# A change to a kernel

A Trainium2 kernel in raw Bass. Each change is traced through the code before it is run; then its result is given, and at the end why.

## The inputs

The reference program's inputs, by name, type and shape:

~~~text
x: float32 [4, 512, 128]
ctx_1024: float32 [4, 77, 128]
L0_xattn_Wq: float32 [128, 128]
L0_xattn_bq: float32 [128]
L0_xattn_Wk: float32 [128, 128]
L0_xattn_bk: float32 [128]
L0_xattn_Wv: float32 [128, 128]
L0_xattn_bv: float32 [128]
L0_xattn_Wo: float32 [128, 128]
L0_xattn_bo: float32 [128]
L0_ffn_w_router: float32 [8, 128]
L0_ffn_Wg: float32 [8, 256, 128]
L0_ffn_Wu: float32 [8, 256, 128]
L0_ffn_Wd: float32 [8, 128, 256]
L0_ffn_sg: float32 [256, 128]
L0_ffn_su: float32 [256, 128]
L0_ffn_sd: float32 [128, 256]
L1_attn_W_qkv: float32 [384, 128]
L1_xattn_ln_media_w: float32 [128]
L1_xattn_ln_media_b: float32 [128]
L1_xattn_ln_lat_w: float32 [128]
L1_xattn_ln_lat_b: float32 [128]
L1_xattn_Wq: float32 [128, 1024]
L1_xattn_bq: float32 [1024]
L1_xattn_Wkv: float32 [128, 2048]
L1_xattn_bkv: float32 [2048]
L1_xattn_Wout: float32 [1024, 128]
L1_xattn_bout: float32 [128]
L1_ffn_cn_w1: float32 [128, 128]
L1_ffn_cn_b1: float32 [128]
L1_ffn_cn_w2: float32 [128, 64]
L1_ffn_cn_b2: float32 [64]
L1_ffn_cn_w3: float32 [64, 32]
L1_ffn_cn_b3: float32 [32]
L1_ffn_cn_w4: float32 [32, 1]
L1_ffn_cn_b4: float32 [1]
L1_ffn_gc_w1: float32 [128, 64]
L1_ffn_gc_b1: float32 [64]
L1_ffn_gc_w2: float32 [64, 32]
L1_ffn_gc_b2: float32 [32]
L1_ffn_gc_w3: float32 [32, 1]
L1_ffn_gc_b3: float32 [1]
L1_ffn_adaptive_range: float32 [1]
~~~

## The kernel

This version passes the check below. Parts that the changes do not touch are left out, as marked.

~~~python
from contextlib import ExitStack
import concourse.bass as bass
from concourse import mybir
F32 = mybir.dt.float32
F32R = mybir.dt.float32r
U32 = mybir.dt.uint32
ACT = mybir.ActivationFunctionType
ALU = mybir.AluOpType
AX = mybir.AxisListType
P = 128
B, S, D = 4, 512, 128
NT = S // P
TILES = B * NT
CK = 77
NH = 16
DH = D // NH
# ... lines 17 to 22 stand in the diff
KB = (KEYS + P - 1) // P
E, HID = 8, 256
EXPERTS = E + 1
HB = HID // P
CYCLES = 3
CHUNKS = (NH * CK + P - 1) // P
HG = 4
HPG = NH // HG
# ... lines 31 to 89 left out
        for kind, b in between0(tt):
# ... lines 91 to 106 left out
def lane_v_tasks():
# ... lines 108 to 111 left out
        for kind, b in between0(tt):
# ... lines 113 to 120 left out
    t += [("kv", 0), ("kv", 1)] + [("oD", 0, h) for h in range(2)]
# ... lines 122 to 125 left out
            t += [("twist", c, b)]
    t += [("back", b) for b in range(B - 2, B)]
    return {key: n for n, key in enumerate(t)}
# ... lines 129 to 134 stand in the diff
NORM_STEPS = {(p, slot): (i, b) for p, b in LAT_STEPS.items() for i, slot in enumerate((1, 3, 4, 6))}
def step_tasks(p):
    t = {}
    if p + 2 < PAIRS:
        t[0], t[3], t[5] = [("Q", p + 2)], [("K", p + 2)], [("Kt", p + 2)]
# ... lines 140 to 157 stand in the diff
    if p in LAT_STEPS:
        t.setdefault(9, []).append(("latT", LAT_STEPS[p]))
    return t
def splits(tasks, slot):
    now = [(key, 0) for key in tasks.get(slot, []) if key[0] in ("Q", "K", "Kt")]
    return ([(key, 1) for key in tasks.get(slot - 1, []) if key[0] in ("Q", "K")] + now
            + [(key, 1) for key, _ in now if key[0] == "Kt"])
# ... lines 165 to 171 stand in the diff
        for slot in range(SLOTS):
            t += step_tasks(p).get(slot, [])
    return {key: n for n, key in enumerate(t + EPILOGUE)}
PJ = proj_tasks()
def decoder(nc, x, ctx, wq0, bq0, wk0, bk0, wv0, bv0, wo0, bo0, w_router, w_g, w_u, w_d, s_g, s_u, s_d, w_qkv,
# ... lines 177 to 179 left out
    with es:
        def sb(name, shape, dt=F32):
            return es.enter_context(nc.sbuf_tensor(name, shape, dt))
        def sem(name):
            return es.enter_context(nc.semaphore(name))
# ... lines 185 to 192 left out
        BIG = sb("BIG", [P, 6656])
# ... lines 194 to 203 left out
        ident = sb("ident", [P, P])
# ... lines 205 to 251 left out
        KVB = sb("KVB", [P, B, D + NH])
        qa_at = (nc.sbuf_base + 31) // 32 * 32
        QA = [[sb(f"QA{r}{h}", [P, S], F32R) for h in range(2)] for r in range(3)]
        KA = [[sb(f"KA{r}{h}", [P, KEYS_PAD], F32R) for h in range(2)] for r in range(3)]
        QB = [[sb(f"QB{r}{h}", [P, S], F32R) for h in range(2)] for r in range(3)]
        KBt = [[sb(f"KB{r}{h}", [P, KEYS_PAD], F32R) for h in range(2)] for r in range(3)]
        mxm = sb("mxm", [P, 2, 2, NT])
# ... lines 259 to 269 stand in the diff
            return nc.alloc_sbuf_tensor_at(name, shape, F32R, offset=at)
        UPHI = over("UPHI", reg_at, [P, 2, EXPERTS * HB, P])
        UPLO = over("UPLO", vxa_at, [P, 2, EXPERTS * HB, P])
        XHI = over("XHI", reg_at + 4 * (6400 - 2 * S), [P, 2, S])
        XLO = over("XLO", xt_at, [P, B, S])
        WQHI, WQLO = over("WQHI", big_at + 4 * 5184, [P, INNER]), over("WQLO", wq1_at, [P, INNER])
        MEDHI, MEDLO = over("MEDHI", big_at + 4 * 6208, [P, B, KEYS_PAD - S]), over("MEDLO", medt_at, [P, B, KEYS_PAD - S])
        WKVHI, WKVLO = over("WKVHI", big_at + 4 * 3072, [P, 2 * INNER]), over("WKVLO", reg_at + 4 * (6400 - 2 * INNER), [P, 2 * INNER])
        LATHI, LATLO = over("LATHI", x_odd_at, [P, B, S]), over("LATLO", xt_at, [P, B, S])
        DG = Y[:].rearrange("p b t d -> p b (t d)")
        RBv = BIG[:, 0:2048].rearrange("p (b n) -> p b n", b=B)
        EX = BIG[:, 2048:6144].rearrange("p (r t n) -> p r t n", r=2, t=NT)
        GX = REG[:, 0:1024].rearrange("p (r n) -> p r n", r=2)
        SM = BIG[:, 0:2 * NH * CK].rearrange("p (r n) -> p r n", r=2)
# ... lines 284 to 286 left out
        ctxn = vflat[0:CK, 3 * NW + 2048 + 2 * B * CK:3 * NW + 2048 + 2 * B * CK + B * D].rearrange("p (b d) -> p b d", b=B)
        KBD = nc.alloc_sbuf_tensor_at("KBD", [P, B, HPG, CK], F32, offset=qa_at)
        VBD = nc.alloc_sbuf_tensor_at("VBD", [P, CHUNKS, B, 3 * (DH + 1)], F32, offset=qa_at + 4 * B * HPG * CK)
        bv1b = BIG[:, 5120:5120 + NHP * P].rearrange("p (c n) -> p c n", c=NHP)
        C0, C0T = Y, XT
        SG = BIG[:, 0:2048].rearrange("p (r n) -> p r n", r=4)
        HX = BIG[:, 2048:5120].rearrange("p (r k n) -> p r k n", r=3, k=HB)
        QD = X_EVEN[:].rearrange("p (b t) n -> p b t n", b=B)
        KD = Y
        VXv = vflat[:, 3 * NW:3 * NW + B * NT * (D + 1)].rearrange("p (b t n) -> p b t n", b=B, t=NT)
        SQ = vflat[:, 3 * NW + B * NT * (D + 1):3 * NW + B * NT * (D + 1) + 2 * NT * D].rearrange("p (a t n) -> p a t n", a=2, t=NT)
        NSQ = 2 * NT * NH
        sums_at = 3 * NW + B * NT * (D + 1) + 2 * NT * D
        SSQ = [vflat[:, sums_at + NSQ * b:sums_at + NSQ * b + NSQ] for b in range(B - 1)] + [BIG[:, 6520:6520 + NSQ]]
# ... lines 301 to 307 stand in the diff
        H1 = BIG[:, 0:2048].rearrange("p (b n) -> p b n", b=B)
        H2 = BIG[:, 2048:4096].rearrange("p (b n) -> p b n", b=B)
        H3 = BIG[:, 4096:6144].rearrange("p (b n) -> p b n", b=B)
        TH = REG[:, 0:2048].rearrange("p (b n) -> p b n", b=B)
        CP = REG[:, 2048:4096].rearrange("p (b n) -> p b n", b=B)
        PS = es.enter_context(nc.psum_tensor("PS", [P, 8, 512], F32))
        def bank_a(n):
            return PS[:, 4 + n % 2, :]
        def bank_v(n):
            return PS[:, 6 + n % 2, :]
        x_in = [sem(f"x_in{b}") for b in range(B)]
        ctx_in, w0_in, moe_in, qkv_in, perc_in, cn_in, wkv_in = (sem(n) for n in ("ctx_in", "w0_in", "moe_in", "qkv_in", "perc_in", "cn_in", "wkv_in"))
        consts = sem("consts")
        a_full, a_free, v_full, v_free = (sem(n) for n in ("a_full", "a_free", "v_full", "v_free"))
        var_ready, rstd_ready, x_ready = sem("var_ready"), sem("rstd_ready"), sem("x_ready")
        dve_seq, act_seq = sem("dve_seq"), sem("act_seq")
        sq_ready, ss_ready, rn_ready, diag_ready = (sem(n) for n in ("sq_ready", "ss_ready", "rn_ready", "diag_ready"))
        dots_ready, sim_ready, exp_ready = sem("dots_ready"), sem("sim_ready"), sem("exp_ready")
        xr_ready = sem("xr_ready")
        wide_hi, wide_lo, lathi_ready, latlo_ready, med_ready = (sem(n) for n in ("wide_hi", "wide_lo", "lathi_ready", "latlo_ready", "med_ready"))
        uphi_ready, uplo_ready, xhi_ready, xlo_ready = (sem(n) for n in ("uphi_ready", "uplo_ready", "xhi_ready", "xlo_ready"))
        vbd_in, bv1_ready, setup_done = (sem(n) for n in ("vbd_in", "bv1_ready", "setup_done"))
        s0_ready, s0_sub, p0_ready = (sem(n) for n in ("s0_ready", "s0_sub", "p0_ready"))
        dl_ready, etop_ready = sem("dl_ready"), sem("etop_ready")
        g_ready, u_ready, silu_ready, h_ready = (sem(n) for n in ("g_ready", "u_ready", "silu_ready", "h_ready"))
        vx_ones, sqq_ready, ssq_ready, lnorm_ready, pow_ready, qkn_ready, spe_ready, sp_ready, kvb_ready = (
            sem(n) for n in ("vx_ones", "sqq_ready", "ssq_ready", "lnorm_ready", "pow_ready", "qkn_ready", "spe_ready", "sp_ready", "kvb_ready"))
        pj_full, pj_free, hi_ready, twin_ready = (sem(n) for n in ("pj_full", "pj_free", "hi_ready", "twin_ready"))
# ... lines 336 to 341 stand in the diff
        WIDE = ([(wq1s[:, 512 * n:512 * n + 512], WQHI[:, 512 * n:512 * n + 512], WQLO[:, 512 * n:512 * n + 512]) for n in range(2)]
                + [(MEDT[:], MEDHI[:], MEDLO[:])]
# ... lines 344 to 353 stand in the diff
                sp.dma_start(XS["0"][:, NT * b:NT * b + NT, :], x[b].rearrange("(t p) d -> p t d", p=P)).then_inc(x_in[b], 16)
            sp.dma_start(ctx_sb[:], ctx.rearrange("b k d -> k b d")).then_inc(ctx_in, 16)
# ... lines 356 to 372 left out
            sp.dma_start(b1s[:, 1, :], bkv1[:, 0:NHP]).then_inc(perc_in, 16)
            sp.dma_start(b1s[:, 2, :], bkv1[:, NHP:2 * NHP]).then_inc(perc_in, 16)
# ... lines 375 to 387 left out
            sp.wait_ge(v_free, LV["v0",] + 1)
# ... lines 389 to 393 left out
            for p in range(PAIRS):
                r = p % 3
                sp.wait_ge(pj_free, PJ["c", p] + 1)
# ... lines 397 to 405 left out
        def _(pool):
            pool.memset(ident[:], 0.0).then_inc(consts, 1)
# ... lines 408 to 421 left out
            pool.affine_select(out=hmask[:], in_=hmask[:], compare_op=ALU.is_ge, fill=0.0, base=0,
                               pattern=[[-DH, NH]], channel_multiplier=1).then_inc(consts, 1)
            pool.wait_ge(consts, 15)
            pool.affine_select(out=hmask[:], in_=hmask[:], compare_op=ALU.is_ge, fill=0.0, base=DH - 1,
                               pattern=[[DH, NH]], channel_multiplier=-1).then_inc(consts, 1)
# ... lines 427 to 431 left out
            def settled(ins):
                setup[0] += 1
                ins.then_inc(setup_done, 1)
                pool.wait_ge(setup_done, setup[0])
# ... lines 436 to 461 left out
            pool.wait_ge(v_free, LV["cb0",] + 1)
            def residual0(b):
                pool.wait_ge(a_full, LA["xT", "B", b] + 1)
                pool.tensor_tensor(xtile("A", b), xtile("A", b), CB0[:].unsqueeze(1).broadcast_to([P, NT, D]), ALU.add).then_inc(xr_ready, 1)
            for b in range(B - 1):
                residual0(b)
            def split_x(b):
                pool.wait_ge(xhi_ready, b + 1)
                pool.wait_ge(v_full, LV["router", b] + 1)
# ... lines 471 to 494 left out
            def invert(b):
                pool.wait_ge(ssq_ready, b + 1)
                pool.tensor_tensor(SSQ[b], SSQ[b], half_neg[:, 0:1].broadcast_to([P, NSQ]), ALU.pow).then_inc(pow_ready, 1)
# ... lines 498 to 509 left out
            rstd(("D", 0))
            rstd(("lat", 0))
            split_lat(0)
# ... lines 513 to 519 stand in the diff
                for h in range(2):
                    own, other = slice(DW * h, DW * h + DW), slice(DW * (1 - h), DW * (1 - h) + DW)
                    pool.wait_ge(hi_ready, 6 * p + {"Q": 0, "K": 2, "Kt": 4}[kind] + h + 1)
                    if kind == "Q":
                        dst, src = QB[r][h][own, :], QA[r][h][own, :]
                    elif kind == "K":
                        dst, src = KA[r][h][other, 0:S], KA[r][h][own, 0:S]
                    else:
                        dst, src = KA[r][h][other, S:KEYS_PAD], KA[r][h][own, S:KEYS_PAD]
                    pool.tensor_copy(dst, src.bitcast(F32)).then_inc(twin_ready, 1)
                    pool.wait_ge(twin_ready, 6 * p + {"Q": 0, "K": 2, "Kt": 4}[kind] + h + 1)
            def residual1(b):
                pool.wait_ge(x_ready, LN["lat", b] + 1)
                pool.tensor_tensor(xtile("D", b), xtile("D", b), CB1[:].unsqueeze(1).broadcast_to([P, NT, D]), ALU.add).then_inc(xr_ready, 1)
                pool.wait_ge(xr_ready, B + b + 1)
            def rstd_alone(key):
                rstd(key)
                pool.wait_ge(rstd_ready, LN[key] + 1)
# ... lines 538 to 546 stand in the diff
                for slot in range(SLOTS):
                    for key in step_tasks(p).get(slot, []):
                        if key[0] in ("Q", "K", "Kt"):
                            twins(key)
                    if p in LAT_STEPS:
                        if slot == 1:
                            rstd_alone(("D", LAT_STEPS[p]))
                        elif slot == 4:
                            rstd_alone(("lat", LAT_STEPS[p]))
                        elif slot == 8:
# ... lines 557 to 567 left out
        def _(act):
# ... lines 569 to 596 left out
            def exp0(tt):
                act.wait_ge(s0_sub, tt + 1)
                act.activation(SM[:, tt % 2, :], SM[:, tt % 2, :], ACT.Exp, scale=SCALE_N).then_inc(p0_ready, 1)
            def exp_top(b):
                act.wait_ge(dl_ready, b + 1)
                act.activation(etop[:, b, :], dl[:, b, :], ACT.Exp).then_inc(etop_ready, 1)
# ... lines 603 to 615 left out
            for tt in range(TILES):
                if tt >= 2:
                    act.wait_ge(v_full, LV["pv0", tt - 2] + 1)
# ... lines 619 to 663 left out
            for n in range(B * EXPERTS * HB):
# ... lines 665 to 667 left out
                act.activation(SG[:, n % 4, :], PS[:, n % 2, :], ACT.Silu).then_inc(silu_ready, 1)
# ... lines 669 to 678 left out
                if n == HB * EXPERTS + 2:
                    act.wait_ge(v_full, LV["cb1",] + 1)
# ... lines 681 to 688 left out
            def soft_exp(b):
                act.wait_ge(qkn_ready, b + 1)
                act.activation(QD[:, b], QD[:, b], ACT.Exp).then_inc(spe_ready, 1)
                act.activation(KD[:, b], KD[:, b], ACT.Exp).then_inc(spe_ready, 1)
            def soft_ln(b):
                act.wait_ge(spe_ready, 2 * b + 2)
                act.activation(QD[:, b], QD[:, b], ACT.Ln, bias=ones[:, 0:1])
                act.activation(KD[:, b], KD[:, b], ACT.Ln, bias=ones[:, 0:1]).then_inc(sp_ready, 1)
            def latents(b):
# ... lines 698 to 703 stand in the diff
                soft_ln(b)
            last = B - 1
            evac(("qT", 0), QTD[:, 0, :])
            evac(("qT", 1), QTD[:, 1, :])
            act.wait_ge(v_full, LV["down", B - 1, E] + 1)
# ... lines 709 to 714 left out
            act.activation(SSQ[last], SSQ[last], ACT.Ln, scale=LN_SCALE).then_inc(act_seq, 1)
            act.wait_ge(act_seq, 1)
            act.activation(SSQ[last], SSQ[last], ACT.Exp, scale=-0.5, bias=lnb[:]).then_inc(lnorm_ready, 1)
# ... lines 718 to 720 left out
            def hi(key, h):
                kind, p = key
                r, hp = p % 3, p % NHP
                n = PJ[key]
                own = slice(DW * h, DW * h + DW)
                act.wait_ge(pj_full, n + 1)
                if p >= 3 and kind == "Q" and h == 0:
                    act.wait_ge(sw_ready, SLOTS * (p - 2))
                if kind == "Q":
                    dst, width, bias = QA[r][h][own, :], S, b1s[own, 0, hp:hp + 1]
                elif kind == "K":
                    dst, width, bias = KA[r][h][own, 0:S], S, b1s[own, 1, hp:hp + 1]
                else:
                    dst, width, bias = KA[r][h][own, S:KEYS_PAD], KEYS_PAD - S, b1s[own, 1, hp:hp + 1]
                act.activation(dst, PS[own, 6 + n % 2, 0:width], ACT.Identity, bias=bias).then_inc(hi_ready, 1)
# ... lines 736 to 741 stand in the diff
                        hi(key, h)
                elif key[0] == "soft":
# ... lines 744 to 747 left out
                elif key[0] == "qT":
                    evac(key, QTD[:, key[1], :])
            for p in range(STEPS):
                tasks = step_tasks(p)
                for slot in range(SLOTS):
                    g = SLOTS * p + slot
                    j = slot % KB
                    rows = min(P, KEYS - P * j)
                    act.wait_ge(sw_ready, g + 1)
                    if g >= 4:
                        act.wait_ge(pv_ready, g - 3)
# ... lines 759 to 766 stand in the diff
            act.wait_ge(cn_in, N_CN)
            global_layers = ((gact1[:], 64, ACT.Gelu, 1.0 / S, gnb[0:64, 0:1]), (gact2[:], 32, ACT.Gelu, 1.0, gnb[0:32, 1:2]),
# ... lines 769 to 771 left out
            for c, group, layer in [(c, group, layer) for c in range(CYCLES) for group in coupling_groups(c) for layer in range(4)]:
                dst, func, scale, bias = layers[layer]
                for b in group:
# ... lines 775 to 778 left out
                    evac(("cn", c, layer, b), dst[:, b, :], func=func, scale=scale, bias=bias)
                if c == 0 and layer < 3:
                    if layer == 2:
                        act.wait_ge(coef_ready, 1)
                    gdst, rows, func, scale, bias = global_layers[layer]
                    evac(("gn", layer), gdst, rows=rows, cols=B, func=func, scale=scale, bias=bias)
        @block.vector
        def _(dve):
            count = [0]
            def link(ins):
                count[0] += 1
                ins.then_inc(dve_seq, 1)
                dve.wait_ge(dve_seq, count[0])
# ... lines 792 to 815 left out
            for b in range(B):
                dve.wait_ge(rn_ready, b + 1)
                dve.tensor_tensor(DG[:, b, :].rearrange("p (t n) -> p t n", t=NT), ident[:].unsqueeze(1).broadcast_to([P, NT, P]),
                                  rn[:, NT * b:NT * b + NT].unsqueeze(2).broadcast_to([P, NT, P]), ALU.mult).then_inc(diag_ready, 1)
            def sims(b):
                for j in range(NT):
# ... lines 822 to 826 left out
                    if b >= 2:
                        dve.wait_ge(v_full, LV["oA", b - 2] + 1)
                    dve.tensor_tensor(EX[:, b % 2, j, :], PS[:, j, :], GX[:, n % 2, :], ALU.mult).then_inc(sim_ready, 1)
            def out_a(b):
# ... lines 831 to 834 left out
                dve.wait_ge(v_full, n + 1)
# ... lines 836 to 842 left out
            def context0():
                n = LV["k0",]
                dve.wait_ge(v_full, n + 1)
# ... lines 846 to 851 left out
                dve.wait_ge(v_full, n + 1)
                dve.tensor_copy(v0x[:, :, :, 0:DH], bank_v(n)[0:CK, :].rearrange("p (b h d) -> p b h d", b=B, h=NH)).then_inc(v_free, 1)
                n = LV["cb0",]
                dve.wait_ge(v_full, n + 1)
# ... lines 856 to 868 left out
            def max_sub(tt):
# ... lines 870 to 876 left out
                dve.tensor_tensor(SM[:, r, :].rearrange("p (a h k) -> p a h k", a=HG, h=HPG), scores,
                                  top0.unsqueeze(3).broadcast_to([P, HG, HPG, CK]), ALU.subtract).then_inc(s0_sub, 1)
            def y_b(b):
                n = LV["yB", b]
                dve.wait_ge(v_full, n + 1)
# ... lines 882 to 885 left out
            def divide0(tt):
                b, t = divmod(tt, NT)
                n = LV["pv0", tt]
                dve.wait_ge(v_full, n + 1)
                o = bank_v(n)[:, 0:NH * (DH + 1)].rearrange("p (h d) -> p h d", h=NH)
                link(dve.reciprocal(r0[:, tt % 2, :], o[:, :, DH]))
                dve.tensor_tensor(C0[:, b, t, :].rearrange("p (h d) -> p h d", h=NH), o[:, :, 0:DH],
                                  r0[:, tt % 2, :].unsqueeze(2).broadcast_to([P, NH, DH]), ALU.mult).then_inc(v_free, 1)
            def route(b):
                n = LV["router", b]
                dve.wait_ge(v_full, n + 1)
# ... lines 897 to 926 left out
                    norm_apply(("B", tt // NT - 1), Y[:, tt // NT - 1], xtile("B", tt // NT - 1))
# ... lines 928 to 936 left out
            def gate(n):
# ... lines 938 to 940 left out
                if e_all >= 3:
                    dve.wait_ge(v_full, LV["down", (e_all - 3) // EXPERTS, (e_all - 3) % EXPERTS] + 1)
                dve.tensor_tensor(HX[:, e_all % 3, k, :], PS[:, 2 + n % 2, :], SG[:, n % 4, :], ALU.mult).then_inc(h_ready, 1)
# ... lines 944 to 956 left out
            def accumulate(e_all):
                b, e = divmod(e_all, EXPERTS)
                n = LV["down", b, e]
                dve.wait_ge(v_full, n + 1)
# ... lines 961 to 977 left out
            for e_all in range(B * EXPERTS):
# ... lines 979 to 986 left out
                if e_all == 0:
                    norm_apply(("B", B - 1), Y[:, B - 1], xtile("B", B - 1))
                    combine(B - 2)
                    dve.wait_ge(perc_in, N_PERC)
                    dve.tensor_copy(bv1b, b1s[:, 2, :].unsqueeze(2).broadcast_to([P, NHP, P])).then_inc(bv1_ready, 1)
# ... lines 992 to 994 left out
                if e_all == BIAS_ROW:
                    n = LV["cb1",]
                    dve.wait_ge(v_full, n + 1)
                    dve.tensor_tensor(CB1[:], bank_v(n)[:, 0:D], bout1s[:], ALU.add).then_inc(v_free, 1)
            def gather_kv(b, kv, freed, n):
                dve.tensor_tensor(KVB[:, b, 0:D].rearrange("p (h d) -> p h d", h=NH), kv[:, 0:D].rearrange("p (h d) -> p h d", h=NH),
                                  hmask_s[:].unsqueeze(2).broadcast_to([P, NH, DH]), ALU.mult)
                dve.tensor_scalar_add(kse[:, b:b + 1], kv[:, D:D + 1], KSUM_EPS).then_inc(freed, 1)
                dve.wait_ge(freed, n + 1)
                dve.tensor_scalar_mul(KVB[:, b, D:D + NH], hmask[:], kse[:, b:b + 1]).then_inc(kvb_ready, 1)
# ... lines 1005 to 1030 left out
            for b in range(2):
                n = LV["kv", b]
                dve.wait_ge(v_full, n + 1)
                gather_kv(b, bank_v(n), v_free, n)
            for h in range(2):
                n = LV["oD", 0, h]
                dve.wait_ge(v_full, n + 1)
# ... lines 1038 to 1045 left out
            def lo(key, h):
                kind, p = key
                r, hp = p % 3, p % NHP
                n = PJ[key]
                dve.wait_ge(hi_ready, 6 * p + {"Q": 0, "K": 2, "Kt": 4}[kind] + h + 1)
                rows, other = slice(DW * h, DW * h + DW), slice(DW * (1 - h), DW * (1 - h) + DW)
                if kind == "Q":
                    lead, dst, width, bias = QA[r][h][rows, :], QA[r][h][other, :], S, b1s[rows, 0, hp:hp + 1]
                elif kind == "K":
                    lead, dst, width, bias = KA[r][h][rows, 0:S], KBt[r][h][rows, 0:S], S, b1s[rows, 1, hp:hp + 1]
                else:
                    width = KEYS_PAD - S
                    lead, dst, bias = KA[r][h][rows, S:KEYS_PAD], KBt[r][h][rows, S:KEYS_PAD], b1s[rows, 1, hp:hp + 1]
                ins = dve.scalar_tensor_tensor(dst, PS[rows, 6 + n % 2, 0:width], bias, lead.bitcast(F32), ALU.add, ALU.subtract)
                if h == 1:
                    ins.then_inc(pj_free, 1)
            def value(key):
                _, b, u = key
# ... lines 1064 to 1074 stand in the diff
                dve.wait_ge(pj_full, n + 1)
                if p >= 2:
                    dve.wait_ge(c_in[(p - 2) % 3], 32 * ((p - 2) // 3 + 1))
                dve.tensor_scalar_mul(crow[:, p % 2, :], PS[0:2 * NT, 6 + n % 2, 0:P], -1.0).then_inc(pj_free, 1)
            def task(key):
                kind = key[0]
                n = PJ[key]
                if kind == "V":
                    value(key)
                elif kind == "c":
                    c_rows(key)
                elif kind == "kv":
                    dve.wait_ge(pj_full, n + 1)
                    gather_kv(key[1], PS[:, 6 + n % 2, :], pj_free, n)
                elif kind == "oD":
                    _, b, h = key
                    dve.wait_ge(pj_full, n + 1)
                    quotient_d(b, h, PS[:, 6 + n % 2, :]).then_inc(pj_free, 1)
                    dve.wait_ge(pj_free, n + 1)
# ... lines 1094 to 1102 stand in the diff
                    dve.wait_ge(xr_ready, B + b + 1)
                    dve.tensor_tensor(Y[:, b], PS[:, 6 + n % 2, :].rearrange("p (t d) -> p t d", t=NT), xtile("D", b), ALU.add).then_inc(pj_free, 1)
            def maxima(p, u):
                h, m = divmod(u, 5)
                g = 10 * p + u
                dve.wait_ge(mu_full, g + 1)
                if m < NT:
                    dve.tensor_reduce(mxm[:, p % 2, h, m:m + 1], PS[:, 2 + g % 2, :], AX.X, ALU.max).then_inc(mu_free, 1)
                else:
                    dve.tensor_reduce(mxt[:, p % 2, h, :], PS[:, 2 + g % 2, 0:NT * (KEYS_PAD - S)].rearrange("p (t k) -> p t k", t=NT),
                                      AX.X, ALU.max).then_inc(mu_free, 1)
                    dve.wait_ge(mu_free, g + 1)
# ... lines 1115 to 1128 stand in the diff
                elif key[0] in ("Q", "K", "Kt"):
                    for h in range(2):
                        lo(key, h)
                elif key[0] in ("soft", "qT"):
                    continue
                else:
                    task(key)
            for p in range(STEPS):
                tasks = step_tasks(p)
                for slot in range(SLOTS):
# ... lines 1139 to 1148 stand in the diff
                        latent_norm(*NORM_STEPS[p, slot])
                    if p % NHP == 1 and p > 1:
                        b = p // NHP - 1
                        if slot == 7:
                            dve.wait_ge(pj_free, PJ["yE", b] + 1)
                            norm_stats(("E", b), Y[:, b])
                        elif slot == 8:
                            norm_apply(("E", b), Y[:, b], xtile("E", b))
                    for key in tasks.get(slot, []):
# ... lines 1158 to 1169 stand in the diff
            for b in range(B):
                dve.wait_ge(a_free, LA["xT", "F", b] + 1)
                dve.tensor_reduce(gsum[:, b:b + 1], FS[:, b, :], AX.X, ALU.add).then_inc(gs_ready, 1)
            dve.wait_ge(a_free, LA["gn", 2] + 1)
            link(dve.tensor_scalar(cB[:], gth[:], ar1[:], 0.7, ALU.mult, ALU.mult))
            link(dve.tensor_scalar_add(cB[:], cB[:], 0.1))
            def back(b):
                n = LV["back", b]
                dve.wait_ge(v_full, n + 1)
# ... lines 1179 to 1183 left out
            for c in range(CYCLES):
                for b in range(B):
# ... lines 1186 to 1191 left out
                    dve.wait_ge(v_full, n + 1)
                    dve.tensor_tensor(CP[:, b, :], CP[:, b, :], bank_v(n), ALU.mult).then_inc(v_free, 1)
# ... lines 1194 to 1199 left out
        def _(pe):
# ... lines 1201 to 1205 left out
            def lane_v(key, emit):
# ... lines 1207 to 1209 left out
                emit(bank_v(n)).then_inc(v_full, 1)
            def mm(dst, lhsT, rhs, start=True, stop=True, **kw):
                return pe.matmul(dst, lhsT, rhs, start=start, stop=stop, **kw)
# ... lines 1213 to 1228 left out
            def dots(b):
# ... lines 1230 to 1232 left out
                for j in range(NT):
                    if b:
                        pe.wait_ge(sim_ready, NT * (b - 1) + j + 1)
                    mm(PS[:, j, :], XT[:, b, P * j:P * j + P], XT[:, b, :]).then_inc(dots_ready, 1)
# ... lines 1237 to 1245 left out
            def context0():
# ... lines 1247 to 1256 left out
                pe.wait_ge(setup_done, 1)
# ... lines 1258 to 1281 left out
            def scores0(tt):
# ... lines 1283 to 1286 left out
                else:
                    pe.wait_ge(v_free, LV["k0",] + 1)
# ... lines 1289 to 1308 left out
            def c_t(b):
                pe.wait_ge(v_free, LV["pv0", NT * b + NT - 1] + 1)
# ... lines 1311 to 1347 left out
            def up(e_all):
# ... lines 1349 to 1354 left out
                for k in range(HB):
# ... lines 1356 to 1358 left out
                    product(PS[:, n % 2, :], UPHI[:, 0, HB * e + k, :], UPLO[:, 0, HB * e + k, :], *parts).then_inc(g_ready, 1)
                    if n >= 2:
                        pe.wait_ge(h_ready, n - 1)
                    product(PS[:, 2 + n % 2, :], UPHI[:, 1, HB * e + k, :], UPLO[:, 1, HB * e + k, :], *parts).then_inc(u_ready, 1)
# ... lines 1363 to 1430 left out
            pe.wait_ge(v_free, LV["oD", 0, 1] + 1)
            pe.wait_ge(silu_ready, B * EXPERTS * HB)
            pe.wait_ge(wide_lo, 5)
            def s_wide(p, slot):
# ... lines 1435 to 1437 left out
                if g == 0:
                    pe.wait_ge(setup_done, N_E_OPERANDS)
# ... lines 1440 to 1444 left out
                dst = PS[0:rows, g % 2, :]
                mm(dst, KA[r][h][:, P * j:P * j + rows], QA[r][h][:], stop=False)
                mm(dst, KBt[r][h][:, P * j:P * j + rows], QB[r][h][:], start=False).then_inc(sw_ready, 1)
            def pv(g):
                p, slot = divmod(g, SLOTS)
                h, j = divmod(slot, KB)
                b, hp = divmod(p, NHP)
                head = 2 * p + h
                rows = min(P, KEYS - P * j)
# ... lines 1454 to 1467 stand in the diff
                if u == 0:
                    pe.wait_ge(twin_ready, 6 * (p + 1))
                    pe.wait_ge(pj_free, PJ["Kt", p] + 1)
                if g >= 2:
                    pe.wait_ge(mu_free, g - 1)
                if m < NT:
                    mm(PS[:, 2 + g % 2, :], QA[r][h][:, P * m:P * m + P], KA[r][h][:, 0:S]).then_inc(mu_full, 1)
                else:
                    w = KEYS_PAD - S
                    for t in range(NT):
                        ins = mm(PS[:, 2 + g % 2, w * t:w * t + w], QA[r][h][:, P * t:P * t + P], KA[r][h][:, S:KEYS_PAD])
                    ins.then_inc(mu_full, 1)
            def task(key):
                n = PJ[key]
                if n >= 2:
                    pe.wait_ge(pj_free, n - 1)
                bank = PS[:, 6 + n % 2, :]
                kind = key[0]
                if kind in ("Q", "K", "Kt"):
                    b, hp = divmod(key[1], NHP)
# ... lines 1488 to 1495 left out
                elif kind == "V":
# ... lines 1497 to 1499 left out
                    j, half = divmod(u, 2)
# ... lines 1501 to 1504 left out
                elif kind == "kv":
                    ins = sum_kv(key[1], bank)
                elif kind == "oD":
# ... lines 1508 to 1511 left out
                elif kind == "latT":
                    b = key[1]
                    pe.wait_ge(x_ready, LN["lat", b] + 1)
                    for t in range(NT):
                        ins = pe.transpose(bank[:, P * t:P * t + P], LAT[:, b, t, :], ident[:])
                elif kind == "c":
# ... lines 1518 to 1531 stand in the diff
                ins.then_inc(pj_full, 1)
            for key in PROLOGUE:
                if key[0] == "max":
                    max_unit(0, key[1])
                elif key[0] == "soft":
                    continue
                elif key[0] == "qT":
                    turn_q(key[1])
                else:
                    task(key)
            for p in range(STEPS):
                tasks = step_tasks(p)
                for slot in range(SLOTS):
                    s_wide(p, slot)
                    if p + 1 < PAIRS:
                        for u in MAX_UNITS.get(slot, []):
                            max_unit(p + 1, u)
                    if SLOTS * p + slot:
                        pv(SLOTS * p + slot - 1)
# ... lines 1551 to 1564 stand in the diff
            def back(b):
                pe.wait_ge(state_ready, B * (CYCLES - 1) + b + 1)
                lane_v(("back", b), transposes([FS[:, b, P * t:P * t + P] for t in range(NT)]))
            layers = ((cn1, FS), (cn2, H1), (cn3, H2), (cn4, H3))
            for c, group, layer in [(c, group, layer) for c in range(CYCLES) for group in coupling_groups(c) for layer in range(4)]:
                w, src = layers[layer]
                if c == 0 and layer == 3:
                    pe.wait_ge(pj_free, len(PJ))
                for b in group:
# ... lines 1574 to 1576 left out
                    elif c == 0 and layer == 0:
# ... lines 1578 to 1603 left out
def kernel(**inputs):
# ... lines 1605 to 1620 left out
    for name in _INS:
# ... lines 1622 to 1624 left out
        args.append(nc.dram_tensor(f"in_{name}", a.shape, mybir.dt.from_np(a.dtype), kind="ExternalInput").ap())
    args.append(nc.dram_tensor("out", (B, S, D), F32, kind="ExternalOutput").ap())
# ... lines 1627 to 1629 left out
~~~

## The check

Each version is built for the chip and then run in the instruction-level simulator with its race detector on. The run must end, and the outputs must be finite and agree with the reference within bounds. A version can fail by a data race, a semaphore race, a deadlock, NaN or inf, wrong values, a read of memory that it has not written, or a refusal by the build. The simulator fills memory that was never written with NaN and refuses most reads of bytes that still belong to an earlier tile.

## Change 1, to the kernel above

~~~diff
--- before.py
+++ after.py
@@ -17,6 +17,7 @@
 DW = 64
 INNER = NH * DW
 NHP = NH // 2
+HALF = NHP // 2
 PAIRS = B * NHP
 KEYS = S + CK
 KEYS_PAD = KEYS + 1
@@ -129,6 +130,7 @@
 LA, LV = lane_a_tasks(), lane_v_tasks()
 SLOTS = 2 * KB
 STEPS = PAIRS
+HEAD_SLOTS = {2: 1, 7: 0}
 MAX_UNITS = {0: [0], 1: [1, 2], 2: [3, 4], 3: [5, 6], 4: [7], 5: [8, 9]}
 OD_STEPS = {(0, 8): (1, 0), (0, 9): (1, 1), (2, 9): (2, 0), (3, 9): (2, 1), (5, 9): (3, 0), (6, 9): (3, 1)}
 LAT_STEPS = {1: 1, 4: 2, 7: 3}
@@ -140,18 +142,13 @@
     if p + 1 < PAIRS:
         t[6] = [("c", p + 1)]
     b, hp = divmod(p, NHP)
-    if b + 1 < B and hp >= NHP - KB:
-        j = hp - (NHP - KB)
-        t[2] = [("V", b + 1, 2 * j)]
-        t[7] = [("V", b + 1, 2 * j + 1)]
-    if b == 0 and hp < NHP - KB:
-        for slot, j in ((2, 2 * hp), (7, 2 * hp + 1)):
+    half, step = divmod(hp, HALF)
+    if b + half < B:
+        for slot, j in ((2, 2 * step), (7, 2 * step + 1)):
             if j < KB:
-                t[slot] = [("V", 0, 2 * j + 1)]
-    if p:
-        t[8] = [("oT", p - 1)]
+                t[slot] = [("V", b + half, 2 * j + 1 - half)]
     if b and hp == 0:
-        t[9] = [("yE", b - 1)]
+        t[6].append(("yE", b - 1))
     for slot in range(8, SLOTS):
         if (p, slot) in OD_STEPS:
             t.setdefault(slot, []).append(("oD",) + OD_STEPS[p, slot])
@@ -165,7 +162,7 @@
 PROLOGUE = ([("Q", 0), ("K", 0), ("Kt", 0), ("soft",), ("V", 0, 0), ("max", 0), ("max", 1), ("V", 0, 2), ("max", 2), ("max", 3),
              ("V", 0, 4), ("max", 4), ("max", 5), ("V", 0, 6), ("max", 6), ("max", 7), ("V", 0, 8), ("max", 8), ("max", 9),
              ("qT", 2), ("c", 0), ("kv", 2), ("Q", 1), ("qT", 3), ("K", 1), ("kv", 3), ("Kt", 1)])
-EPILOGUE = [("oT", PAIRS - 1), ("yE", B - 1)]
+EPILOGUE = [("yE", B - 1)]
 def proj_tasks():
     t = [key for key in PROLOGUE if key[0] not in ("max", "soft", "qT")]
     for p in range(STEPS):
@@ -259,11 +256,11 @@
         mxt = sb("mxt", [P, 2, 2, NT])
         cmx = sb("cmx", [P, 2, 2, NT])
         crow = sb("crow", [2 * NT, 2, P])
-        rden = sb("rden", [P, 2, NT])
         vxa_at = nc.sbuf_base
-        VXA = sb("VXA", [P, 2, KB, NH, DW + 1])
+        VXA = sb("VXA", [P, 2 * KB * NH * (DW + 1)])
+        VX = VXA[:, 0:KB * NHP * 3 * DW].rearrange("p (j c n d) -> p j c n d", j=KB, c=NHP, n=3)
         NW = HB * EXPERTS * D
-        vflat = VXA[:].rearrange("p a j h d -> p (a j h d)")
+        vflat = VXA[:, :]
         up_weights = vflat[:, 0:2 * NW].rearrange("p (a k d) -> p a k d", a=2, d=P)
         wgT, wuT, wdT = (vflat[:, NW * n:NW * n + NW].rearrange("p (k d) -> p k d", d=P) for n in range(3))
         def over(name, at, shape):
@@ -301,7 +298,7 @@
         QTD = XT
         LAT, LATT = Y, XT
         PX = BIG[:, 0:2048].rearrange("p (r n) -> p r n", r=4)
-        CT = BIG[:, 2048:2048 + 2 * NT * P].rearrange("p (r t n) -> p r t n", r=2, t=NT)
+        RD = BIG[:, 2048:2048 + S]
         OT = REG[:, 0:NHP * S].rearrange("p (c n) -> p c n", c=NHP)
         wkv1s = REG[:, 6400 - 2 * INNER:6400]
         FS = XT
@@ -336,6 +333,7 @@
         mu_full, mu_free, cm_ready = (sem(n) for n in ("mu_full", "mu_free", "cm_ready"))
         c_in = [sem(f"c_in{r}") for r in range(3)]
         sw_ready, pw_ready, pv_ready, on_ready = (sem(n) for n in ("sw_ready", "pw_ready", "pv_ready", "on_ready"))
+        ln_ready, rd_ready = sem("ln_ready"), sem("rd_ready")
         gs_ready, coef_ready, state_ready, out_sem = (sem(n) for n in ("gs_ready", "coef_ready", "state_ready", "out_sem"))
         block = es.enter_context(nc.Block())
         N_W0, N_MOE, N_QKV, N_PERC, N_CN = 16 * 8, 16 * 6, 16 * 2, 16 * 10, 16 * 15
@@ -344,10 +342,12 @@
                 + [(wkv1s[:, 512 * n:512 * n + 512], WKVHI[:, 512 * n:512 * n + 512], WKVLO[:, 512 * n:512 * n + 512]) for n in range(4)])
         N_CONST = 20
         N_VBD = 16 * len(value_pieces())
-        N_POOL = 23
+        N_POOL = 22
         N_E_OPERANDS = 20
         def xtile(k, b):
             return XS[k][:, NT * b:NT * b + NT, :]
+        def value_and_ones(j, hp, h, rows):
+            return VX[0:rows, j, hp, h:h + 2, :].rearrange("p n d -> p (n d)")
         @block.sync
         def _(sp):
             for b in range(B):
@@ -513,7 +513,8 @@
             split_wide(5)
             split_wide(6)
             pool.wait_ge(v_full, LV["down", B - 1, E] + 1)
-            settled(pool.memset(VXA[:, 0, :, :, DW:DW + 1], 1.0))
+            pool.wait_ge(v_full, LV["kv", 1] + 1)
+            settled(pool.memset(VX[:, :, :, 1, :], 1.0))
             def twins(key):
                 kind, p = key
                 r = p % 3
@@ -538,9 +539,6 @@
             for key in PROLOGUE:
                 if key[0] in ("Q", "K", "Kt"):
                     twins(key)
-                elif key == ("kv", B - 1):
-                    pool.wait_ge(pj_full, PJ["kv", B - 1] + 1)
-                    settled(pool.memset(VXA[:, 1, :, :, DW:DW + 1], 1.0))
             pool.wait_ge(v_free, LV["cb1",] + 1)
             residual1(0)
             for p in range(STEPS):
@@ -698,6 +696,7 @@
                 evac(("latT", b), LATT[:, b, :], func=ACT.Identity, scale=lnw[:, 2:3], bias=lnw[:, 3:4])
                 act.wait_ge(a_free, LA["latT", b] + 1)
                 act.activation(LATHI[:, b, :], LATT[:, b, :], ACT.Copy).then_inc(lathi_ready, 1)
+            act.preload_act_table_set("natural_log_exp_and_others")
             for b in range(2):
                 soft_exp(b)
             for b in range(2):
@@ -736,6 +735,15 @@
             def lat_lead(b):
                 act.wait_ge(pj_free, PJ["latT", b] + 1)
                 act.activation(LATHI[:, b, :], LATT[:, b, :], ACT.Copy).then_inc(lathi_ready, 1)
+            def head_sums(head):
+                h = head % 2
+                own, sums = slice(DW * h, DW * h + DW), slice(DW * (1 - h), DW * (1 - h) + DW)
+                act.wait_ge(pv_ready, KB * (head + 1))
+                if head >= 2:
+                    act.wait_ge(on_ready, head - 1)
+                act.activation(RD[own, :], PS[sums, 4 + h, :], ACT.Ln).then_inc(ln_ready, 1)
+                act.wait_ge(ln_ready, head + 1)
+                act.activation(RD[own, :], RD[own, :], ACT.Exp, scale=-1.0).then_inc(rd_ready, 1)
             for key in PROLOGUE:
                 if key[0] in ("Q", "K", "Kt"):
                     for h in range(2):
@@ -759,8 +767,11 @@
                     act.activation(PX[0:rows, g % 4, :], PS[0:rows, g % 2, :], ACT.Exp, scale=SCALE_W).then_inc(pw_ready, 1)
                     for key, h in splits(tasks, slot):
                         hi(key, h)
+                    if slot in HEAD_SLOTS and 2 * p - HEAD_SLOTS[slot] >= 0:
+                        head_sums(2 * p - HEAD_SLOTS[slot])
                     if slot == 1 and p - 1 in LAT_STEPS:
                         lat_lead(LAT_STEPS[p - 1])
+            head_sums(2 * PAIRS - 1)
             act.wait_ge(on_ready, 2 * PAIRS)
             for b in range(B - 1):
                 evac(("xT", "F", b), FS[:, b, :])
@@ -1064,11 +1075,15 @@
                 n = PJ[key]
                 j, half = divmod(u, 2)
                 rows = min(P, KEYS - P * j)
-                if b < 2 and u == 0:
-                    dve.wait_ge(setup_done, N_E_OPERANDS + b)
+                if b == 0 and u == 0:
+                    dve.wait_ge(setup_done, N_E_OPERANDS)
+                if b and u == 0:
+                    dve.wait_ge(pv_ready, SLOTS * (NHP * b - NHP // 2))
+                if b and u == 1:
+                    dve.wait_ge(pv_ready, SLOTS * NHP * b)
                 dve.wait_ge(pj_full, n + 1)
-                dve.tensor_copy(VXA[0:rows, b % 2, j, 8 * half:8 * half + 8, 0:DW],
-                                PS[0:rows, 6 + n % 2, :].rearrange("p (h d) -> p h d", h=8)).then_inc(pj_free, 1)
+                dve.tensor_copy(VX[0:rows, j, HALF * half:HALF * half + HALF, 0:3:2, :],
+                                PS[0:rows, 6 + n % 2, :].rearrange("p (c n d) -> p c n d", c=HALF, n=2)).then_inc(pj_free, 1)
             def c_rows(key):
                 p = key[1]
                 n = PJ[key]
@@ -1094,9 +1109,6 @@
                 elif kind == "latT":
                     dve.wait_ge(pj_full, n + 1)
                     dve.tensor_scalar(LATT[:, key[1], :], PS[:, 6 + n % 2, :], lnw[:, 2:3], lnw[:, 3:4], ALU.mult, ALU.add).then_inc(pj_free, 1)
-                elif kind == "oT":
-                    dve.wait_ge(pj_full, n + 1)
-                    dve.tensor_copy(OT[:, key[1] % NHP, :], PS[:, 6 + n % 2, :]).then_inc(pj_free, 1)
                 else:
                     b = key[1]
                     dve.wait_ge(pj_full, n + 1)
@@ -1115,14 +1127,12 @@
                     dve.tensor_tensor(cmx[:, p % 2, h, :], mxm[:, p % 2, h, :], mxt[:, p % 2, h, :], ALU.max).then_inc(cm_ready, 1)
             def head_out(head):
                 p, h = divmod(head, 2)
-                b = p // NHP
-                o = PS[:, 4 + head % 2, 0:NT * (DW + 1)].rearrange("p (t d) -> p t d", t=NT)
-                dve.wait_ge(pv_ready, KB * (head + 1))
-                link(dve.reciprocal(rden[:, head % 2, :], o[:, :, DW]))
-                if p >= 2:
-                    dve.wait_ge(pj_full, PJ["oT", p - 2] + 1)
-                dve.tensor_tensor(CT[:, p % 2, :, DW * h:DW * h + DW], o[:, :, 0:DW],
-                                  rden[:, head % 2, :].unsqueeze(2).broadcast_to([P, NT, DW]), ALU.mult).then_inc(on_ready, 1)
+                b, hp = divmod(p, NHP)
+                own = slice(DW * h, DW * h + DW)
+                dve.wait_ge(rd_ready, head + 1)
+                if b and hp == 0:
+                    dve.wait_ge(pj_full, PJ["yE", b - 1] + 1)
+                dve.tensor_tensor(OT[own, hp, :], PS[own, 4 + h, :], RD[own, :], ALU.mult).then_inc(on_ready, 1)
             for key in PROLOGUE:
                 if key[0] == "max":
                     maxima(0, key[1])
@@ -1139,10 +1149,8 @@
                     if p + 1 < PAIRS:
                         for u in MAX_UNITS.get(slot, []):
                             maxima(p + 1, u)
-                    if slot == 0 and p:
-                        head_out(2 * p - 1)
-                    if slot == KB:
-                        head_out(2 * p)
+                    if slot - 1 in HEAD_SLOTS and 2 * p - HEAD_SLOTS[slot - 1] >= 0:
+                        head_out(2 * p - HEAD_SLOTS[slot - 1])
                     for key, h in splits(tasks, slot - 1):
                         lo(key, h)
                     if (p, slot) in NORM_STEPS:
@@ -1158,12 +1166,11 @@
                         if key[0] not in ("Q", "K", "Kt"):
                             task(key)
             head_out(2 * PAIRS - 1)
-            task(EPILOGUE[0])
             dve.wait_ge(cn_in, N_CN)
             dve.tensor_scalar_mul(cbias[:, 0:1], cnb[:, 3:4], 0.5)
             dve.tensor_scalar_mul(cA[:], ar1[:], 0.3)
             dve.tensor_scalar_mul(cbias[:, 1:2], gnb[:, 2:3], 0.5).then_inc(coef_ready, 1)
-            task(EPILOGUE[1])
+            task(EPILOGUE[0])
             dve.wait_ge(pj_free, PJ["yE", B - 1] + 1)
             norm_stats(("E", B - 1), Y[:, B - 1])
             norm_apply(("E", B - 1), Y[:, B - 1], xtile("E", B - 1))
@@ -1454,14 +1461,11 @@
                 pe.wait_ge(pw_ready, g + 1)
                 if j == 0 and head >= 2:
                     pe.wait_ge(on_ready, head - 1)
-                if j == 0 and hp == 0 and h == 0:
-                    pe.wait_ge(pj_free, PJ["V", b, 2 * KB - (1 if b else 2)] + 1)
-                if j == 0 and h == 0 and p == NHP // 2:
-                    pe.wait_ge(pj_free, PJ["V", 0, 2 * KB - 1] + 1)
-                for t in range(NT):
-                    ins = mm(PS[:, 4 + head % 2, (DW + 1) * t:(DW + 1) * (t + 1)], PX[0:rows, g % 4, P * t:P * t + P],
-                             VXA[0:rows, b % 2, j, 2 * hp + h, :], start=j == 0 and t == 0, stop=j == KB - 1, skip_group_check=True)
-                ins.then_inc(pv_ready, 1)
+                if j == 0 and h == 0 and hp == 0:
+                    pe.wait_ge(pj_free, PJ["V", b, 2 * KB - 2] + 1)
+                if j == 0 and h == 0 and hp == HALF:
+                    pe.wait_ge(pj_free, PJ["V", b, 2 * KB - 1] + 1)
+                mm(PS[:, 4 + h, :], value_and_ones(j, hp, h, rows), PX[0:rows, g % 4, :], start=j == 0, stop=j == KB - 1).then_inc(pv_ready, 1)
             def max_unit(p, u):
                 h, m = divmod(u, 5)
                 g, r = 10 * p + u, p % 3
@@ -1518,14 +1522,9 @@
                     p = key[1]
                     pe.wait_ge(cm_ready, 2 * (p + 1))
                     ins = pe.transpose(bank[0:2 * NT, 0:P], cmx[:, p % 2].rearrange("p h t -> p (h t)"), ident[:])
-                elif kind == "oT":
-                    p = key[1]
-                    pe.wait_ge(on_ready, 2 * (p + 1))
-                    for t in range(NT):
-                        ins = pe.transpose(bank[:, P * t:P * t + P], CT[:, p % 2, t, :], ident[:])
                 else:
                     b = key[1]
-                    pe.wait_ge(pj_free, PJ["oT", NHP * b + NHP - 1] + 1)
+                    pe.wait_ge(on_ready, 2 * NHP * (b + 1))
                     for t in range(NT):
                         for c in range(NHP):
                             ins = mm(bank[:, P * t:P * t + P], OT[:, c, P * t:P * t + P], wout1s[:, c, :], start=c == 0, stop=c == NHP - 1)
@@ -1551,14 +1550,13 @@
                     for key in tasks.get(slot, []):
                         task(key)
             pv(SLOTS * STEPS - 1)
-            task(EPILOGUE[0])
             def input_f(b):
                 pe.wait_ge(x_ready, LN["E", b] + 1)
                 lane_a(("xT", "F", b), transposes(tiles_of(xtile("E", b))))
             pe.wait_ge(on_ready, 2 * PAIRS)
             for b in range(B - 1):
                 input_f(b)
-            task(EPILOGUE[1])
+            task(EPILOGUE[0])
             pe.wait_ge(cn_in, N_CN)
             pe.wait_ge(setup_done, N_POOL)
             global_layers = ((gn1, gsum, 64), (gn2, gact1, 32), (gn3, gact2, P))
~~~

### Trace

1. Hunks in order.
- `HALF = 4`.
- `HEAD_SLOTS = {2: 1, 7: 0}`.
- `step_tasks`: V units rescheduled, `oT` gone, `yE` moved from slot 9 to slot 6.
- `EPILOGUE` reduced to one task.
- `rden` removed. `VXA` becomes flat, with `VX` `[P,5,8,3,64]` over its start.
- `CT` becomes `RD` = BIG 2048..2559.
- Semaphores `ln_ready` and `rd_ready` added. `N_POOL` 23 to 22. `value_and_ones` added.
- Pool: one ones memset over `VX[:, :, :, 1, :]` after `LV["kv",1]`; the second memset is gone.
- ACT: a table preload and `head_sums`.
- DVE: V copy with new waits, `oT` removed, `head_out` rewritten.
- PE: `pv` becomes one matmul with operands swapped, `oT` removed, `yE` waits on `on_ready`.

2. Sizes. KEYS = 589, KB = 5, SLOTS = 10, NHP = 8, PAIRS = 32. The old `VXA` held 2·5·16·65 = 10400 elements and the new one 2·5·16·65 = 10400. `VX` takes 5·8·3·64 = 7680, so it fits. SBUF shrinks by `rden`.

3. Does the larger single `VX` hit live data? NW = 2·9·128 = 2304. `wdT` is 4608..6911 and `VXv` starts at 6912. `VX` runs to 7679, so it covers the first 768 elements of `VXv`: all of batch 0 (516) and part of batch 1. Batch 2 starts at offset 1032 and stays clear, as do SQ (from 8976) and SSQ. The memset waits for the last `down` and for `v_full` of `("kv", 1)`, by which time PE has read batches 0 and 1. The first V copy waits `setup_done >= 20`, set after that memset. `kv` 2 and 3 read only bytes past `VX`. The overlap is covered.

4. Could that Pool wait deadlock? Lane V orders `kv` 0, `kv` 1, then `oD` 0. Pool has already done `rstd(("D", 0))` and `split_lat(0)`, which follow `oD` 0 by name. Part of that chain is left out, but nothing printed makes `kv` 1 need a later Pool instruction.

5. `setup_done` count. The retained memset is still the 20th; the removed one was the 21st. Two later settled operations make 22, which agrees with `N_POOL`. DVE no longer waits for 21. The counts agree.

6. V schedule. For p = 0, half = 0 and step = 0 give V(0,1) at slot 2 and V(0,3) at slot 7. p = 1 gives 5 and 7, p = 2 gives 9 (j = 5 is dropped), p = 3 gives none. p = 4 gives V(1,0), V(1,2); p = 6 gives V(1,8). p = 8 gives V(1,1). p = 26 gives V(3,9). At p = 28, b + half = 4, so nothing. Batch 0 even units are in the prologue. Every unit appears once.

7. Overwrite of live V. V(1,0) replaces pairs 0..3 and waits `pv_ready >= 10*(8-4) = 40`, which is steps 0..3 complete. PE issued pv(39) at step 4 slot 0, before the slot 2 task. V(1,1) replaces pairs 4..7 and waits 80, with pv(79) issued at step 8 slot 0. Later units follow on DVE. Readers: at hp 0, `PJ["V", b, 8]`; at hp 4, `PJ["V", b, 9]`, done at 8b+2. Both sides hold.

8. Are the V inputs available? `latT` 1 comes at step 1 slot 9, V(1,0) at step 4; `latT` 3 comes at step 7, V(3,0) at step 20. The last V moves from step 23 to step 26, but Q/K for pair 31 still run at step 29 with the same batch's latents. Next-phase weight loads are in left-out lines, so their guard cannot be read; sp's visible wait in its loop over the pairs follows `PJ["c", p]`.

9. Is the layout right? The bank holds 8 heads × 64, viewed as c=4, n=2, copied to n = 0 and 2 through `0:3:2`. h = 0 takes [v0, ones]; h = 1 takes [ones, v1]. Each is rows × 128 contiguous. The stationary operand is 128 columns, the moving one 512, and the output is `[128,512]`, one bank. For h = 0, values sit on 0..63 and sums on 64..127; h = 1 is reversed. `own` and `sums` in `head_sums` match. `OT[own, hp, :]` is what transposing CT gave: head h at rows 64h. For j = 4, rows = 77 on both operands, so unwritten rows stay unread.

10. `start=j==0` clears the whole bank over all quadrants and overwrites it; heads h = 0 and 1 use banks 4 and 5, so no group clears another's bits.

11. Bank handshake, middle trip p = 8. Head 15: pv(79) at PE slot 0; ACT slot 2 waits `pv_ready >= 80`; DVE slot 3 waits `rd_ready >= 16`, then `on_ready` = 16. Head 16: pv(80) needs `on_ready >= 15`, from step 7 slot 8. pv(85) at PE slot 6 needs 16. ACT slot 7 waits pv_ready 85, with pv(84) issued at PE slot 5. Last: head 63 is handled after the loops, ACT waiting 320 and `on_ready >= 62`. No wait points forward.

12. Do ACT and DVE meet in one bank? DVE reads bank 4+h only after `rd_ready`, which follows ACT's Ln on it. PE rewrites it after `on_ready`. ACT's next Ln reads the other bank. No collision is possible.

13. RD reuse. Ln to Exp is separated by `act.wait_ge(ln_ready, head + 1)`. Rows of `own` are last read by head-2, and `on_ready >= head-1` covers that. Head 1 uses the other rows. The old HX bytes there were read by PE long before its `pv_ready`. H2 returns to these bytes after ACT's `on_ready` 64 wait.

14. OT. `head_out(0)` writes REG 0..511 at step 0 slot 8, earlier than the old step 1. UPHI there is dead once the experts end; WKVLO starts at 4352, beyond OT's 4096. `yE` b waits `on_ready >= 16(b+1)`: 16 at p = 8 slot 6, supplied at DVE slot 3. Head 16 writes OT pair 0 at slot 8 after `pj_full` of `yE` 0. Later pairs follow on DVE. WAR is closed.

15. `yE` order. `t[6]` exists for p = 8, 16, 24 since p+1 < 32. DVE at slot 6 does Kt's `lo`, then c, then yE, matching PJ, so `pj_free` counts stay true. `norm_stats(("E", b))` at p = 9 waits for `yE` 0. `Y[:, b]` as latents is no longer needed after step 7. OD tasks at slot 8 use `setdefault`, so a missing list is harmless.

16. Operands. ACT reads PSUM at partition 64 and writes SBUF at 0, both fp32 and aligned. DVE's multiply has one PSUM input and one SBUF input on the same partitions. Sums of exponentials are positive, so Ln is finite; exp(-ln) costs about the page's 165 ULP, near 1e-5 relative. The Trainium skill, in its ScalarE activation page, places exp and ln together in `natural_log_exp_and_others`, so the preload name is a real set. Whether the builder accepts the call at that point is unseen.

17. Epilogue. PE waits `on_ready` 64 before lane A reuses banks 4 and 5; ACT waits likewise. `EPILOGUE[0]` is `yE` 3 on both sides, and `len(PJ)` follows the new list.

18. Weighing: no fault was found. The riskiest new access is the ones memset and V copies over `VXv`'s first 768 elements, closed by `pool.wait_ge(v_full, LV["kv", 1] + 1)`. Remaining doubt lies in the preload call and hidden REG users. The forecast is a pass.

Verdict before the run: it passes the check (chance of passing: 80 in 100).

### Result

The version passed the check. It also gave the right result on a Trainium2 chip.

## Why change 1 passed

A near version failed with a data race:

~~~text
PsumBankConflict: PSUM bank conflict (core 0): PE WRITE(PS) and the earlier Activation READ(PS) both use PSUM bank 7, partitions 64-95, and nothing orders them: the earlier instruction is Activation instruction #503 and engine PE is only synchronized with Activation instructions through #502.
Prior Instruction I-2180 : ACT Activation wait:S[pj_full]>=68 out=[dt.float32r@KA11_set+37760:[[590, 64], [1, 512]]] in=[dt.float32@PS_set+265728:[[4096, 64], [1, 512]], dt.float32@b1s_set+1546:[[24, 64], [1, 1]], 1, 0] func=ActivationFunctionType.Identity  update:S[hi_ready]++1
[cut]
~~~

From that version to this one:

~~~diff
--- before.py
+++ after.py
@@ -132,5 +132,4 @@
 STEPS = PAIRS
 HEAD_SLOTS = {2: 1, 7: 0}
-YE_SLOT = 4
 MAX_UNITS = {0: [0], 1: [1, 2], 2: [3, 4], 3: [5, 6], 4: [7], 5: [8, 9]}
 OD_STEPS = {(0, 8): (1, 0), (0, 9): (1, 1), (2, 9): (2, 0), (3, 9): (2, 1), (5, 9): (3, 0), (6, 9): (3, 1)}
@@ -150,5 +149,5 @@
                 t[slot] = [("V", b + half, 2 * j + 1 - half)]
     if b and hp == 0:
-        t[YE_SLOT] = [("yE", b - 1)]
+        t[6].append(("yE", b - 1))
     for slot in range(8, SLOTS):
         if (p, slot) in OD_STEPS:
~~~

The fragile place is the shared count `pj_free`. PE's `task` reuses a bank after `pe.wait_ge(pj_free, n - 1)`, which is sound only if DVE increments in `PJ` order.

`splits` delays K's second half by one slot. K is a slot 3 task, so DVE runs `lo(K, 1)`, whose increment frees the bank, in slot 5.

The near version put `yE` in slot 4, so its increment came before K's. At step 8, K of pair 10 is n = 67 (bank 7, `pj_full>=68`, `KA11`), `yE` is 68 and Kt is 69. Kt waits for 68, which 67 earlier increments plus `yE`'s meet while ACT's `hi(K, 1)` may still read bank 7. Before Kt in slot 5, PE's `pv` waits on `pw_ready` for ACT's slot 4 `Exp`, the activation that ACT issues just before `hi(K, 1)`, which fits "only synchronized with Activation instructions through #502". The PE write is likely Kt's; the message as shown does not name it.

Here `t[6].append(("yE", b - 1))` places `yE` after `c`. In slot 6 DVE first runs both Kt halves through `splits(tasks, slot - 1)`, then `c`, then `yE`, so increments follow `PJ`. The counting rule comes from the code. The PSUM page calls two engines in one bank and quadrant at once a hardware error. The near version on a chip: not run.

The trace in hindsight. Step 15 decided it: "Kt's `lo`, then c, then yE, matching PJ" is the order the near version broke. Step 18 ranks the memset over `VXv` as the riskiest access; the near run shows that the order closed in step 15 was a real hazard too.

Step 5 rested on left-out lines for "Two later settled operations", as did step 8 on the later weight loads and step 14 on the last use of UPHI. The result settles for this check that the build accepts the preload call and that the `setup_done` total of 22 can be reached. The correct chip run supports the exp and ln accuracy for the inputs used.

To carry over. When a task is moved in a schedule where one counter frees alternating PSUM banks, list the consumer's increments in executed order, split halves included, and compare them with the producer's numbering.
